# A change to a kernel

A Trainium2 kernel in raw Bass. Each change is traced through the code before it is run; then its result is given, and at the end why.

## The inputs

From the reference program:

~~~python
kernel_name = 'mk_adaln_attn_ffn_d1_seqx_r4_61bf44'
~~~

The reference program's inputs, by name, type and shape:

~~~text
x: float32 [32, 64, 256]
itok_B_0_7: int32 [32]
itok_B_0_8: int32 [32]
L0_cond_weight: float32 [8, 256, 256]
L0_cond_bias: float32 [8, 256]
L0_attn_Wq: float32 [256, 256]
L0_attn_bq: float32 [256]
L0_attn_Wk: float32 [256, 256]
L0_attn_bk: float32 [256]
L0_attn_Wv: float32 [256, 256]
L0_attn_bv: float32 [256]
L0_attn_Wo: float32 [256, 256]
L0_attn_bo: float32 [256]
L0_attn_alpha: float32 [16, 5]
L0_attn_phi: float32 [16, 5]
L0_attn_temperature: float32 [1]
L0_attn_gamma: float32 [256]
L0_attn_beta: float32 [256]
L0_cond2_W1: float32 [10, 256, 64]
L0_cond2_b1: float32 [10, 64]
L0_cond2_W2: float32 [10, 64, 256]
L0_cond2_b2: float32 [10, 256]
L0_cond2_gamma: float32 [10, 256]
L0_cond2_beta: float32 [10, 256]
L0_ffn_wf: float32 [256, 256]
L0_ffn_uf: float32 [256, 256]
L0_ffn_bf: float32 [256]
L0_ffn_wi: float32 [256, 256]
L0_ffn_ui: float32 [256, 256]
L0_ffn_bi: float32 [256]
L0_ffn_wc: float32 [256, 256]
L0_ffn_uc: float32 [256, 256]
L0_ffn_bc: float32 [256]
L0_ffn_wo: float32 [256, 256]
L0_ffn_uo: float32 [256, 256]
L0_ffn_bo: float32 [256]
L0_ffn_in_c: float32 [256]
~~~

## The kernel

This version passes the check below. Parts that the changes do not touch are left out, as marked.

~~~python
import math
from contextlib import ExitStack
import concourse.bass as bass
from concourse import mybir
P = 128
F32 = mybir.dt.float32
I32 = mybir.dt.int32
ALU = mybir.AluOpType
ACT = mybir.ActivationFunctionType
B, L, D = 32, 64, 256
KC = D // P
H, HD = 16, 16
GB = 8
NG = B // GB
NT = GB * L
HC = H // KC
NP = H // 2
PC = NP // KC
TB = 2
TC = GB // TB
NTILE = KC * TC
A = 64
NF = 5
FREQS = (31.0, 37.0, 41.0, 43.0, 47.0)
NSUB, NLANG = 8, 10
EPS_LN, EPS_W = 1e-5, 1e-10
GATES = 3
WC_COLS = KC * D + KC
WA_COLS = KC * A + 3 * KC
W2_COLS = D + 1
TURN_BITS = 20
TURN = float(1 << TURN_BITS)
PI_LOW = 3.1415925
ROUND = 1.5 * 2.0 ** 23
TWO_PI_HI = 6.28125
TWO_PI_LO = 2 * math.pi - TWO_PI_HI
C_BQ, C_BK, C_BO, C_GAMMA, C_BETA, C_BOUT = 0, 2, 4, 6, 8, 10
C_TEMP, C_EPS = 12, 13
C_ALPHA = 14
C_PHI = C_ALPHA + NP * NF
C_COLS = C_PHI + NP * NF
LINKS = 11
REC_SLOT = 5
UNITS = 2 * NF + 1
WEIGHTED_AT = {1: 4, 4: 5, 7: 6}
TILE_AT = {1: 0, 2: 1, 3: 2, 4: 3}
SINES_AT = {1: 6, 4: 7, 6: 8}
WEIGHTS_AT = {2: 5, 5: 6, 7: 7}
def wait(eng, sem, value):
    if not (isinstance(value, int) and value <= 0):
        eng.wait_ge(sem, value)
def build(nc, x_in, ids_in, small_in, cond_in, down_in, up_in, wq_in, wk_in, wv_in, bv_in, wo_in,
          gate_w_in, gate_u_in, gate_b_in, c0_in, c0t_in, wout_in, uout_in, eye_in, out):
    with ExitStack() as ctx:
        def sb(name, shape, dt=F32):
            return ctx.enter_context(nc.sbuf_tensor(name, shape, dt))
        def pb(name, shape, dt=F32):
            return ctx.enter_context(nc.psum_tensor(name, shape, dt))
        def sem(name):
            return ctx.enter_context(nc.semaphore(name))
        ids = sb("ids", [1, 2 * B], I32)
        small = sb("small", [P, C_COLS])
# ... lines 63 to 66 left out
        wo = sb("wo", [P, KC, D])
# ... lines 68 to 71 left out
        uout = sb("uout", [P, KC, D])
        eye = sb("eye", [P, P])
        mean_w = sb("mean_w", [P, P])
        pair_ones = sb("pair_ones", [P, 32])
        qs = sb("qs", [P, 4])
        bqs = sb("bqs", [P, KC])
        phase = sb("phase", [P, NP * NF])
# ... lines 79 to 89 left out
        rden = sb("rden", [P, NT])
        xr = sb("xr", [P, KC, NT])
        wa = sb("wa", [P, GB, WA_COLS])
        w2 = sb("w2", [A, GB, W2_COLS])
        oT = sb("oT", [P, KC, NT])
        sq = sb("sq", [P, KC, NT])
        rstd = sb("rstd", [P, NT])
        x1g = sb("x1g", [P, KC, NT])
        hT = sb("hT", [A, GB, L])
        zT = sb("zT", [P, KC, NT])
        x1_dram = nc.dram_tensor("x1_kept", (NG, P, KC, NT), F32, kind="Internal").ap()
        x1_all = qm[:].rearrange("p c b u k n -> p (c b u k n)").rearrange("p (o g n) -> p o g n", o=2, g=NG)[:, 0]
        go_all = sb("go_all", [P, NG, KC, NT])
        cst = sb("cst", [P, P])
        cT = sb("cT", [P, KC, L])
        pre = sb("pre", [P, GATES * P])
        gat = sb("gat", [P, GATES * P])
# ... lines 107 to 109 left out
        pr = pb("pr", [P, KC, NT])
# ... lines 111 to 113 left out
        pgate = pb("pgate", [P, NT])
        pgates = (pgate[:, 0:GATES * P], pr[:, 0, 0:GATES * P])
        pct = pr[:, 1, 0:P]
        small_in_s, front_in, attention_in, rest_in = sem("small_in"), sem("front_in"), sem("attention_in"), sem("rest_in")
        ids_s, setup_pool, setup_dve = sem("ids_loaded"), sem("setup_pool"), sem("setup_dve")
        setup_link, rest_link = sem("setup_link"), sem("rest_link")
        x_loaded, wc_loaded, xr_loaded, wa_loaded = sem("x_loaded"), sem("wc_loaded"), sem("xr_loaded"), sem("wa_loaded")
# ... lines 121 to 126 left out
        score_part, score_ready, w_ready = sem("score_part"), sem("score_ready"), sem("w_ready")
        pv_done, att_part, att_ready = sem("pv_done"), sem("att_part"), sem("att_ready")
        o_done, o_ready = sem("o_done"), sem("o_ready")
        mean_done, dev_ready, sq_ready = sem("mean_done"), sem("dev_ready"), sem("sq_ready")
        var_done, std_ready = sem("var_done"), sem("std_ready")
        x1_ready, x1_kept, down_done, h_ready = sem("x1_ready"), sem("x1_kept"), sem("down_done"), sem("h_ready")
        up_done, x2_ready, z_ready = sem("up_done"), sem("x2_ready"), sem("z_ready")
        go_done, go_kept = sem("go_done"), sem("go_kept")
        gate_done, pre_ready, gate_ready, cell = sem("gate_done"), sem("pre_ready"), sem("gate_ready"), sem("cell")
        c_ready, ct_done, ct_ready = sem("c_ready"), sem("ct_done"), sem("ct_ready")
# ... lines 137 to 140 left out
        attention_consts = ((wv, wv_in), (bv, bv_in), (wo, wo_in), (eye, eye_in))
        rest_consts = ((wout, wout_in), (gate_w, gate_w_in), (gate_u, gate_u_in), (gate_b, gate_b_in), (cst, c0_in),
                       (cT, c0t_in), (uout, uout_in))
        block = ctx.enter_context(nc.Block())
        def scal(col):
            return small[:, col:col + 1]
        def by_batch(ap):
            return ap.rearrange("p (b n) -> p b n", b=GB)
        def rounds(eng, step, first=True):
            if first:
                step(0, rest=False, attention=True, front=True)
# ... lines 152 to 156 left out
        def _(sp):
            def load_front(g):
                sp.dma_start(xg[:], x_in[bass.ds(g, 1)].rearrange("a p c n -> p (a c) n")).then_inc(x_loaded, 16)
                for b in range(GB):
                    s = sp.value_load(ids[0:1, bass.ds(g * GB + b, 1)], min_val=0, max_val=NSUB - 1)
                    sp.dma_start(wc[:, b, :], cond_in[bass.ds(s, 1)].rearrange("a p n -> p (a n)")).then_inc(wc_loaded, 16)
            def load_rest(g):
                sp.dma_start(xr[:], x_in[bass.ds(g, 1)].rearrange("a p c n -> p (a c) n")).then_inc(xr_loaded, 16)
                for b in range(GB):
                    s = sp.value_load(ids[0:1, bass.ds(g * GB + (B + b), 1)], min_val=0, max_val=NLANG - 1)
                    sp.dma_start(wa[:, b, :], down_in[bass.ds(s, 1)].rearrange("a p n -> p (a n)")).then_inc(wa_loaded, 16)
                    sp.dma_start(w2[:, b, :], up_in[bass.ds(s, 1)].rearrange("a p n -> p (a n)")).then_inc(wa_loaded, 16)
            def spread_q(g):
                sp.wait_ge(q_ready, g + 1)
                for c in range(KC):
                    for h in range(HC):
                        r = slice(HD * h, HD * h + HD)
                        sp.dma_start(qm[r, c, :, h % 2, h // 2, :], by_batch(qT[r, c, :])).then_inc(qm_loaded[c], 16)
            sp.dma_start(ids[:, :], ids_in).then_inc(ids_s, 16)
            sp.dma_start(small[:], small_in).then_inc(small_in_s, 16)
            sp.wait_ge(ids_s, 16)
            load_front(0)
            for consts, loaded in ((front_consts, front_in), (attention_consts, attention_in), (rest_consts, rest_in)):
                for dst, src in consts:
                    sp.dma_start(dst[:], src).then_inc(loaded, 16)
            sp.wait_ge(setup_pool, 6)
            spread_q(0)
            def step(i, rest, attention, front):
                if front:
                    sp.wait_ge(y_ready, i + 1)
                    load_front(i + 1)
                if rest:
                    sp.wait_ge(rest_free, i)
                    load_rest(i - 1)
                if front:
                    spread_q(i + 1)
            rounds(sp, step)
            sp.wait_ge(s_done, NG * NTILE)
            sp.wait_ge(x1_kept, 16 * NG)
            sp.dma_start(x1_all.rearrange("p g (c n) -> p g c n", c=KC), x1_dram.rearrange("g p c n -> p g c n")).then_inc(x1_loaded, 16)
            with sp.Fori(0, NG) as g:
                sp.wait_ge(tail_out, g + 1)
                sp.dma_start(out[bass.ds(g, 1)].rearrange("a p c n -> p (a c) n"),
                             go_all[:, bass.ds(g, 1), :, :].rearrange("p a c n -> p (a c) n")).then_inc(stored, 16)
            sp.wait_ge(stored, 16 * NG)
        @block.gpsimd
        def _(pool):
            pool.memset(qm[:], 0.0).then_inc(setup_pool, 1)
            pool.memset(mean_w[:], 1.0 / D).then_inc(setup_pool, 1)
            pool.memset(pair_ones[:], 0.0).then_inc(setup_pool, 1)
            pool.memset(vz[:], 0.0).then_inc(setup_pool, 1)
            pool.wait_ge(setup_pool, 4)
            pool.memset(pair_ones[0:L, 0:HD], 1.0).then_inc(setup_pool, 1)
            pool.memset(pair_ones[L:P, HD:2 * HD], 1.0).then_inc(setup_pool, 1)
            pool.wait_ge(setup_pool, 6)
            pool.sem_inc(rest_free, 1)
            with pool.Fori(0, NG) as g:
                pool.wait_ge(x1_ready, g + 1)
                pool.dma_start(x1_dram[bass.ds(g, 1)].rearrange("a p c n -> p (a c) n"), x1g[:]).then_inc(x1_kept, 16)
        @block.tensor
        def _(pe):
            def project(dst, w, src):
                for oc in range(KC):
                    for kc in range(KC):
                        mm = pe.matmul(dst[:, oc, :], w[:, kc, oc * P:(oc + 1) * P], src[:, kc, :],
                                       start=(kc == 0), stop=(kc == KC - 1))
                return mm
            def average(dst, src):
                for kc in range(KC):
                    mm = pe.matmul(dst, mean_w[:, :], src[:, kc, :], start=(kc == 0), stop=(kc == KC - 1))
                return mm
            def condition(g, batches):
                if batches[0] == 0:
                    pe.wait_ge(x_loaded, g * 16 + 16)
                    pe.wait_ge(wc_loaded, g * (16 * GB) + 16 * GB)
                for b in batches:
                    for oc in range(KC):
                        for kc in range(KC):
                            mm = pe.matmul(pf[:, oc, b * L:(b + 1) * L], wc[:, b, kc * D + oc * P:kc * D + (oc + 1) * P],
                                           xg[:, kc, b * L:(b + 1) * L], start=(kc == 0), stop=(kc == KC - 1))
                if batches[-1] == GB - 1:
                    mm.then_inc(cond_done, 1)
            def queries(g):
                pe.wait_ge(y_ready, g + 1)
                project(pf, wq, yT).then_inc(q_done, 1)
            def keys(g):
                pe.wait_ge(q_ready, g + 1)
                project(pf, wk, yT).then_inc(k_done, 1)
            def values(g):
                pe.wait_ge(k_ready, g + 1)
                pvw = pf[:].rearrange("p c (b n) -> p (c b) n", n=P)
                for b in range(GB):
                    for kc in range(KC):
                        for u in range(2):
                            mm = pe.matmul(pvw[u * L:(u + 1) * L, b, :], yT[:, kc, b * L:(b + 1) * L], wv[:, kc, u, :],
                                           start=(kc == 0), stop=(kc == KC - 1))
                mm.then_inc(v_done, 1)
            def scores(g, tiles):
                for t in tiles:
                    c = t // TC
                    if t % TC == 0:
                        pe.wait_ge(k_ready, g + 1)
                        pe.wait_ge(qm_loaded[c], g * (16 * HC) + 16 * HC)
                    wait(pe, s_copied, g * NTILE + t)
                    for n in range(TB):
                        b = (t % TC) * TB + n
                        for u in range(2):
                            mm = pe.matmul(ps[u * L:(u + 1) * L, n * PC * L:(n + 1) * PC * L],
                                           kT[:, c, b * L:(b + 1) * L], qm[:, c, b, u, :, :], start=True, stop=True)
                    mm.then_inc(s_done, 1)
            def weighted(g, p):
                m = slice(32 * (p % PC), 32 * (p % PC) + 32)
                pe.wait_ge(w_ready, g * NP + (p + 1))
                if p == 0:
                    pe.wait_ge(v_ready, g + 1)
                if p % PC == 0:
                    wait(pe, att_ready, g * KC + p // PC)
                for b in range(GB):
                    pe.matmul(pnum[m, b * L:(b + 1) * L], vz[:, b, p, :], sc[:, p, b, :], start=True, stop=True)
                pe.matmul(pden[m, :], pair_ones[:, :], sc[:, p, :, :], start=True, stop=True).then_inc(pv_done, 1)
            def output_projection(g):
                pe.wait_ge(att_ready, g * KC + KC)
                project(pr, wo, att).then_inc(o_done, 1)
            def mean(g, n):
                pe.wait_ge((o_ready, x2_ready)[n], g + 1)
                average(pr[:, 0, :], oT).then_inc(mean_done, 1)
            def variance(g, n):
                pe.wait_ge(sq_ready, g * 2 + (n + 1))
                average(pr[:, 1, :], sq).then_inc(var_done, 1)
            def adapter_down(g):
                pe.wait_ge(x1_ready, g + 1)
                pe.wait_ge(wa_loaded, g * (32 * GB) + 32 * GB)
                for b in range(GB):
                    for kc in range(KC):
                        mm = pe.matmul(pr[0:A, 0, b * L:(b + 1) * L], wa[:, b, kc * A:(kc + 1) * A],
                                       x1g[:, kc, b * L:(b + 1) * L], start=(kc == 0), stop=(kc == KC - 1))
                mm.then_inc(down_done, 1)
            def adapter_up(g):
                pe.wait_ge(h_ready, g + 1)
                for b in range(GB):
                    for oc in range(KC):
                        mm = pe.matmul(pr[:, oc, b * L:(b + 1) * L], w2[:, b, oc * P:(oc + 1) * P], hT[:, b, :],
                                       start=True, stop=True)
                mm.then_inc(up_done, 1)
            def input_gates(g, t):
                for kc in range(KC):
                    for u in range(2):
                        pe.matmul(pgates[t % 2][u * L:(u + 1) * L, :], zT[:, kc, t * L:(t + 1) * L],
                                  gate_w[:, kc, u, :], start=(kc == 0), stop=False)
            def state_gates(g, t):
                wait(pe, ct_ready, g * GB + t)
                for kc in range(KC):
                    for u in range(2):
                        mm = pe.matmul(pgates[t % 2][u * L:(u + 1) * L, :], cT[:, kc, :], gate_u[:, kc, u, :],
                                       start=False, stop=(kc == KC - 1))
                mm.then_inc(gate_done, 1)
            def state_transposed(g, t):
                pe.wait_ge(c_ready, g * GB + (t + 1))
                pe.transpose(pct, cst[:, :], eye[:, :]).then_inc(ct_done, 1)
            def output_part(g):
                project(pf, wout, zT).then_inc(go_done, 1)
            condition(0, range(GB))
            pe.wait_ge(front_in, 16 * len(front_consts))
            queries(0)
            keys(0)
            scores(0, range(TC))
            pe.wait_ge(attention_in, 16 * len(attention_consts))
            pe.wait_ge(setup_pool, 6)
            def step(i, rest, attention, front):
                r, a, f = i - 1, i, i + 1
                half = GB // 2
                if rest:
                    pe.wait_ge(rest_in, 16 * len(rest_consts))
                if rest:
                    weighted(r, NP - 1)
# ... lines 332 to 336 left out
                if attention:
                    scores(a, range(TC + TC // 2, NTILE))
                if rest:
                    mean(r, 0)
                if front:
                    pe.wait_ge(v_ready, a + 1)
                    condition(f, range(half))
                if rest:
                    variance(r, 0)
                if front:
                    condition(f, range(half, GB))
                if attention:
# ... lines 349 to 357 left out
                if front:
                    keys(f)
                if rest:
                    mean(r, 1)
                if attention:
                    weighted(a, 2)
                if rest:
                    variance(r, 1)
                if attention:
                    weighted(a, 3)
                if rest:
                    pe.wait_ge(z_ready, r + 1)
                    input_gates(r, 0)
                for t in range(GB):
# ... lines 372 to 393 left out
        def _(act):
            def queries(g):
                act.wait_ge(q_done, g + 1)
                for c in range(KC):
                    op = act.activation(qT[:, c, :], pf[:, c, :], ACT.Identity, scale=qs[:, 0:1], bias=bqs[:, c:c + 1])
                op.then_inc(q_ready, 1)
            def keys(g):
                act.wait_ge(k_done, g + 1)
                for c in range(KC):
                    op = act.activation(kT[:, c, :], pf[:, c, :], ACT.Identity, bias=scal(C_BK + c))
                op.then_inc(k_ready, 1)
            def copy_scores(g, tiles):
                for t in tiles:
                    c, b = t // TC, (t % TC) * TB
                    act.wait_ge(s_done, g * NTILE + (t + 1))
                    act.activation(sc[:, c * PC:(c + 1) * PC, b:b + TB, :].rearrange("p k b n -> p b k n"),
                                   ps[:, :].rearrange("p (b k n) -> p b k n", b=TB, k=PC), ACT.Copy).then_inc(s_copied, 1)
            def sines(g, p):
                act.wait_ge(angle_ready, g * NP + (p + 1))
                a = ang[:, p % 2, :, :].rearrange("p f n -> p (f n)")
                act.activation(a.bitcast(F32), a, ACT.Sin, scale=2 * PI_LOW / TURN, bias=qs[:, 3:4]).then_inc(sine_ready, 1)
            def weights(g, p):
                act.wait_ge(score_ready, g * NP + (p + 1))
                w = sc[:, p, :, :].rearrange("p b n -> p (b n)")
                act.activation(w, w, ACT.Sigmoid).then_inc(w_ready, 1)
            def output_bias(g):
                act.wait_ge(o_done, g + 1)
                for c in range(KC):
                    op = act.activation(oT[:, c, :], pr[:, c, :], ACT.Identity, bias=scal(C_BO + c))
                op.then_inc(o_ready, 1)
            def squares(g, n):
                act.wait_ge(dev_ready, g * 2 + (n + 1))
                act.activation(sq[:], oT[:], ACT.Square).then_inc(sq_ready, 1)
            def deviation(g, n):
                act.wait_ge(var_done, g * 2 + (n + 1))
                act.activation(rstd[:, :], pr[:, 1, :], ACT.Sqrt, bias=scal(C_EPS)).then_inc(std_ready, 1)
            def keep_output_part(g):
                act.wait_ge(go_done, g + 1)
                act.activation(go_all[:, bass.ds(g, 1), :, :].rearrange("p a c n -> p (a c n)"),
                               pf[:].rearrange("p c n -> p (c n)"), ACT.Copy).then_inc(go_kept, 1)
            def gates(g, t):
                act.wait_ge(pre_ready, g * GB + (t + 1))
                act.activation(gat[:, 0:2 * P], pre[:, 0:2 * P], ACT.Sigmoid).then_inc(gate_ready, 1)
                act.activation(gat[:, 2 * P:3 * P], pre[:, 2 * P:3 * P], ACT.Tanh).then_inc(gate_ready, 1)
            act.wait_ge(small_in_s, 16)
            act.wait_ge(setup_dve, 1)
            queries(0)
            keys(0)
            copy_scores(0, range(TC))
            sines(0, 0)
            def step(i, rest, attention, front):
                r, a, f = i - 1, i, i + 1
                for s in range(REC_SLOT):
                    if rest and s == 4:
                        deviation(r, 1)
                    if attention:
                        sines(a, s + 1)
                    if attention and s == 0:
                        copy_scores(a, range(TC, TC + TC // 2))
                    if rest and s == 0:
                        output_bias(r)
                    if attention and s == 0:
                        copy_scores(a, range(TC + TC // 2, NTILE))
                    if rest and s == 1:
                        squares(r, 0)
                        deviation(r, 0)
                    if front and s == 2:
                        queries(f)
                    if front and s == 3:
                        keys(f)
                    if rest and s == 3:
                        squares(r, 1)
                    if attention:
                        weights(a, s)
                for t in range(GB):
                    if rest:
                        gates(r, t)
                        if t == 0:
                            keep_output_part(r)
                    if front and t in TILE_AT:
                        copy_scores(f, [TILE_AT[t]])
                    s = SINES_AT.get(t)
                    if s is not None and attention and s < NP:
                        sines(a, s)
                    if s == NP and front:
                        sines(f, 0)
                    if attention and t in WEIGHTS_AT:
                        weights(a, WEIGHTS_AT[t])
            rounds(act, step)
            act.wait_ge(hoc_done, 1)
            for c in range(KC):
                act.activation(hoc[:, c, :], pr[:, c, 0:L], ACT.Identity, bias=scal(C_BOUT + c)).then_inc(hoc_ready, 1)
# ... lines 486 to 490 left out
        def _(dve):
            done = [0]
            def setup(ins):
                done[0] += 1
                ins.then_inc(setup_link, 1)
                dve.wait_ge(setup_link, done[0])
            dve.wait_ge(small_in_s, 16)
            setup(dve.scalar_tensor_tensor(out=qs[:, 1:2], in0=scal(C_TEMP), scalar=-1.0, in1=scal(C_TEMP), op0=ALU.mult,
                                           op1=ALU.max))
# ... lines 500 to 511 left out
            dve.tensor_scalar(phase[:, :], phase[:, :], TURN / (2 * math.pi), TURN / 2, ALU.mult,
                              ALU.add).then_inc(setup_dve, 1)
            dve.wait_ge(setup_dve, 1)
            dve.wait_ge(setup_pool, 6)
            def conditioned(g):
                dve.wait_ge(cond_done, g + 1)
                for c in range(KC):
                    bias = wc[:, :, KC * D + c:KC * D + c + 1].to_broadcast([P, GB, L])
                    op = dve.tensor_tensor(by_batch(yT[:, c, :]), by_batch(pf[:, c, :]), bias, ALU.add)
                op.then_inc(y_ready, 1)
            def values(g):
                dve.wait_ge(v_done, g + 1)
                vw = pf[:].rearrange("p c (b k d) -> p (c b) k d", k=NP, d=HD)
                for u in range(2):
                    r = slice(u * L, (u + 1) * L)
                    bias = bv[r, :].rearrange("p (o k d) -> p o k d", o=1, d=HD).to_broadcast([L, GB, NP, HD])
                    op = dve.tensor_tensor(vz[r, :, :, u * HD:(u + 1) * HD], vw[r], bias, ALU.add)
                op.then_inc(v_ready, 1)
# ... lines 530 to 538 left out
            def angles(g, p):
                for f in range(NF):
                    angle(g, p, f)
            def wrap(g, p):
                dve.wait_ge(angle_raw, g * (NP * NF) + NF * (p + 1))
                a = ang[:, p % 2, :, :].rearrange("p f n -> p (f n)")
                dve.tensor_scalar(a, a, (1 << TURN_BITS) - 1, None, ALU.bitwise_and).then_inc(angle_ready, 1)
# ... lines 546 to 560 left out
            def divided(g, c):
                n = g * (2 * KC) + 2 * c
                dve.wait_ge(pv_done, g * NP + PC * (c + 1))
                dve.tensor_scalar(rden[:, :], pden[:, :], EPS_W, None, ALU.add).then_inc(att_part, 1)
                dve.wait_ge(att_part, n + 1)
                dve.reciprocal(rden[:, :], rden[:, :]).then_inc(att_part, 1)
                dve.wait_ge(att_part, n + 2)
                dve.tensor_tensor(att[:, c, :], pnum[:, :], rden[:, :], ALU.mult).then_inc(att_ready, 1)
                dve.wait_ge(att_ready, g * KC + (c + 1))
            links = [0]
            def link(g, ins):
                links[0] += 1
                ins.then_inc(rest_link, 1)
                dve.wait_ge(rest_link, g * LINKS + links[0])
            def less_mean(g, n):
                dve.wait_ge(mean_done, g * 2 + (n + 1))
                for c in range(KC):
                    op = dve.tensor_tensor(oT[:, c, :], oT[:, c, :], pr[:, 0, :], ALU.subtract)
                op.then_inc(dev_ready, 1)
            def reciprocal_deviation(g, n):
                dve.wait_ge(dev_ready, g * 2 + (n + 1))
                dve.wait_ge(std_ready, g * 2 + (n + 1))
                link(g, dve.reciprocal(rstd[:, :], rstd[:, :]))
            def residual(g):
                reciprocal_deviation(g, 0)
                dve.wait_ge(xr_loaded, g * 16 + 16)
                for c in range(KC):
                    link(g, dve.scalar_tensor_tensor(out=oT[:, c, :], in0=oT[:, c, :], scalar=scal(C_GAMMA + c),
                                                     in1=rstd[:, :], op0=ALU.mult, op1=ALU.mult))
                for c in range(KC):
                    op = dve.scalar_tensor_tensor(out=x1g[:, c, :], in0=oT[:, c, :], scalar=scal(C_BETA + c),
                                                  in1=xr[:, c, :], op0=ALU.add, op1=ALU.add)
                op.then_inc(x1_ready, 1)
            def hidden(g):
                dve.wait_ge(down_done, g + 1)
                link(g, dve.tensor_tensor(hT[:], by_batch(pr[0:A, 0, :]), w2[:, :, D:D + 1].to_broadcast([A, GB, L]), ALU.add))
                dve.tensor_scalar(hT[:], hT[:], 0.0, None, ALU.max).then_inc(h_ready, 1)
            def of_language(c, k):
                col = KC * A + KC * k + c
                return wa[:, :, col:col + 1].to_broadcast([P, GB, L])
            def adapted(g):
                dve.wait_ge(up_done, g + 1)
                dve.wait_ge(x1_ready, g + 1)
                for c in range(KC):
                    link(g, dve.tensor_tensor(oT[:, c, :], x1g[:, c, :], pr[:, c, :], ALU.add))
                for c in range(KC):
                    op = dve.tensor_tensor(by_batch(oT[:, c, :]), by_batch(oT[:, c, :]), of_language(c, 0), ALU.add)
                op.then_inc(x2_ready, 1)
                dve.wait_ge(x2_ready, g + 1)
            def modulated(g):
                reciprocal_deviation(g, 1)
                for c in range(KC):
                    link(g, dve.tensor_tensor(oT[:, c, :], oT[:, c, :], rstd[:, :], ALU.mult))
                for c in range(KC):
                    link(g, dve.tensor_tensor(by_batch(oT[:, c, :]), by_batch(oT[:, c, :]), of_language(c, 1), ALU.mult))
                for c in range(KC):
                    op = dve.tensor_tensor(by_batch(zT[:, c, :]), by_batch(oT[:, c, :]), of_language(c, 2), ALU.add)
                op.then_inc(z_ready, 1)
                dve.wait_ge(z_ready, g + 1)
                dve.wait_ge(x1_kept, g * 16 + 16)
                dve.sem_inc(rest_free, 1)
            def gate_sum(g, t):
                dve.wait_ge(gate_done, g * GB + (t + 1))
                dve.tensor_tensor(pre[:, :], pgates[t % 2], gate_b[:, :], ALU.add).then_inc(pre_ready, 1)
            def cell_step(g, t):
                dve.wait_ge(gate_ready, g * (2 * GB) + (2 * t + 1))
                dve.tensor_tensor(fc[:, 0, :], gat[:, 0:P], cst[:, :], ALU.mult).then_inc(cell, 1)
                dve.wait_ge(gate_ready, g * (2 * GB) + (2 * t + 2))
                dve.tensor_tensor(fc[:, 1, :], gat[:, P:2 * P], gat[:, 2 * P:3 * P], ALU.mult).then_inc(cell, 1)
                dve.wait_ge(cell, g * (2 * GB) + (2 * t + 2))
                dve.tensor_tensor(cst[:, :], fc[:, 0, :], fc[:, 1, :], ALU.add).then_inc(c_ready, 1)
            def state_copy(g, t):
                dve.wait_ge(ct_done, g * GB + (t + 1))
                dve.tensor_copy(cT[:].rearrange("p c n -> p (c n)"), pct).then_inc(ct_ready, 1)
            conditioned(0)
            angles(0, 0)
            wrap(0, 0)
            def step(i, rest, attention, front):
                r, a, f = i - 1, i, i + 1
                links[0] = 0
                for s in range(REC_SLOT):
                    if attention:
                        angles(a, s + 1)
                        wrap(a, s + 1)
                    if rest and s == 0:
                        divided(r, KC - 1)
                    if rest and s == 1:
                        less_mean(r, 0)
                    if attention and s == 1:
                        values(a)
                    if front and s == 2:
                        conditioned(f)
                    if rest and s == 2:
                        residual(r)
                    if rest and s == 3:
                        adapted(r)
                    if attention and s == 4:
                        divided(a, 0)
                    if attention:
                        for k in range(NF - 1):
                            add_sine(a, s, k)
                    if rest and s == 2:
                        hidden(r)
                    if rest and s == 3:
                        less_mean(r, 1)
                    if rest and s == 4:
                        modulated(r)
                    if attention:
                        add_sine(a, s, NF - 1)
                for n in range(UNITS * (NP - REC_SLOT)):
                    s, k = REC_SLOT + n // UNITS, n % UNITS
                    t, part = n // 4, n % 4
                    if rest and t < GB:
                        if part == 0:
                            gate_sum(r, t)
                        if part == 2:
                            cell_step(r, t)
                        if part == 3:
                            state_copy(r, t)
                    if k <= NF and s + 1 < NP and attention:
                        next_angles(a, s + 1, k)
                    if k <= NF and s + 1 == NP and front:
                        next_angles(f, 0, k)
                    if k > NF and attention:
                        add_sine(a, s, k - NF - 1)
                assert not rest or links[0] == LINKS, links[0]
# ... lines 687 to 697 left out
_OUT = (NG, P, KC, NT)
def kernel(**inputs):
# ... lines 700 to 703 left out
    def chunked(w):
        o, i = w.shape
        return w.T.reshape(i // P, P, o).transpose(1, 0, 2)
    def cols(v):
        return v.reshape(KC, P).T
# ... lines 709 to 714 left out
    small = np.concatenate([cols(a["L0_attn_bq"]), cols(a["L0_attn_bk"]), cols(a["L0_attn_bo"]), cols(a["L0_attn_gamma"]),
                            cols(a["L0_attn_beta"]), cols(a["L0_ffn_bo"]), np.broadcast_to(rows, (P, rows.size)),
                            by_pair(a["L0_attn_alpha"]), by_pair(a["L0_attn_phi"])], axis=1)
    cond = a["L0_cond_weight"].transpose(0, 2, 1).reshape(NSUB, KC, P, D).transpose(0, 2, 1, 3).reshape(NSUB, P, KC * D)
    cond = np.concatenate([cond, a["L0_cond_bias"].reshape(NSUB, KC, P).transpose(0, 2, 1)], axis=2)
    down = a["L0_cond2_W1"].reshape(NLANG, KC, P, A).transpose(0, 2, 1, 3).reshape(NLANG, P, KC * A)
    down = np.concatenate([down] + [a["L0_cond2_" + n].reshape(NLANG, KC, P).transpose(0, 2, 1) for n in ("b2", "gamma", "beta")], axis=2)
    up = np.concatenate([a["L0_cond2_W2"], a["L0_cond2_b1"][:, :, None]], axis=2)
    wv = chunked(a["L0_attn_Wv"]).reshape(P, KC, NP, 2, HD).transpose(0, 1, 3, 2, 4).reshape(P, KC, 2, P)
    bv = a["L0_attn_bv"].reshape(NP, 2, HD).transpose(1, 0, 2).reshape(2, 1, P)
    def gate_cols(ws):
        w = np.stack([chunked(w).reshape(P, KC, 2, P) for w in ws], axis=3)
        return w.reshape(P, KC, 2, GATES * P)
# ... lines 728 to 741 left out
    for name, v in arrays.items():
        v = np.ascontiguousarray(v)
        feeds[f"in_{name}"] = v
        args.append(nc.dram_tensor(f"in_{name}", v.shape, mybir.dt.from_np(v.dtype), kind="ExternalInput").ap())
    args.append(nc.dram_tensor("out_t", _OUT, F32, kind="ExternalOutput").ap())
# ... lines 747 to 751 left out
~~~

## The check

Each version is built for the chip and then run in the instruction-level simulator with its race detector on. The run must end, and the outputs must be finite and agree with the reference within bounds. A version can fail by a data race, a semaphore race, a deadlock, NaN or inf, wrong values, a read of memory that it has not written, or a refusal by the build. The simulator fills memory that was never written with NaN and refuses most reads of bytes that still belong to an earlier tile. The race detector takes semaphore waits and drains, with what follows from them, as order. Queue order serves between TensorE's matmuls and transposes, except in the row-tile case below; on another engine it does not order a compute instruction's write after an earlier compute instruction's read, whatever the distance. It also counts as data races, when nothing orders them, two engines on one PSUM bank and 32-partition quadrant, reads included; two matmuls from different row tiles of one tiling mode into one bank and quadrant; and two Pool instructions in which different Q7 cores both read or both write the same 16 partitions, the cores being counted from each operand's start partition. A wait on an engine's compute instruction covers its earlier compute instructions. Most reads of SBUF or PSUM bytes last written under another tensor's name are refused, padding included.

## Change 1, to the kernel above

~~~diff
--- before.py
+++ after.py
@@ -28,6 +28,8 @@
 WC_COLS = KC * D + KC
 WA_COLS = KC * A + 3 * KC
 W2_COLS = D + 1
+A1 = A + 1
+NCK = 4
 TURN_BITS = 20
 TURN = float(1 << TURN_BITS)
 PI_LOW = 3.1415925
@@ -39,7 +41,7 @@
 C_ALPHA = 14
 C_PHI = C_ALPHA + NP * NF
 C_COLS = C_PHI + NP * NF
-LINKS = 11
+LINKS = 7
 REC_SLOT = 5
 UNITS = 2 * NF + 1
 WEIGHTED_AT = {1: 4, 4: 5, 7: 6}
@@ -72,6 +74,11 @@
         uout = sb("uout", [P, KC, D])
         eye = sb("eye", [P, P])
         mean_w = sb("mean_w", [P, P])
+        centre = sb("centre", [P, KC, D])
+        pick = sb("pick", [P, NCK, P])
+        wo_mean = sb("wo_mean", [P, KC])
+        bo = sb("bo", [P, KC])
+        up_mean = sb("up_mean", [A1, NLANG])
         pair_ones = sb("pair_ones", [P, 32])
         qs = sb("qs", [P, 4])
         bqs = sb("bqs", [P, KC])
@@ -90,16 +97,18 @@
         rden = sb("rden", [P, NT])
         xr = sb("xr", [P, KC, NT])
         wa = sb("wa", [P, GB, WA_COLS])
-        w2 = sb("w2", [A, GB, W2_COLS])
+        w2 = sb("w2", [A1, GB, W2_COLS])
         oT = sb("oT", [P, KC, NT])
         sq = sb("sq", [P, KC, NT])
-        rstd = sb("rstd", [P, NT])
+        dev = sb("dev", [P, P])
         x1g = sb("x1g", [P, KC, NT])
-        hT = sb("hT", [A, GB, L])
+        hT = sb("hT", [A1, GB, L])
         zT = sb("zT", [P, KC, NT])
         x1_dram = nc.dram_tensor("x1_kept", (NG, P, KC, NT), F32, kind="Internal").ap()
         x1_all = qm[:].rearrange("p c b u k n -> p (c b u k n)").rearrange("p (o g n) -> p o g n", o=2, g=NG)[:, 0]
         go_all = sb("go_all", [P, NG, KC, NT])
+        up_dram = nc.dram_tensor("up_centred", (NLANG, A1, W2_COLS), F32, kind="Internal").ap()
+        up_all = go_all[0:A1].rearrange("p g c n -> p (g c n)")[:, 0:NLANG * W2_COLS].rearrange("p (l n) -> p l n", l=NLANG)
         cst = sb("cst", [P, P])
         cT = sb("cT", [P, KC, L])
         pre = sb("pre", [P, GATES * P])
@@ -127,10 +136,12 @@
         score_part, score_ready, w_ready = sem("score_part"), sem("score_ready"), sem("w_ready")
         pv_done, att_part, att_ready = sem("pv_done"), sem("att_part"), sem("att_ready")
         o_done, o_ready = sem("o_done"), sem("o_ready")
-        mean_done, dev_ready, sq_ready = sem("mean_done"), sem("dev_ready"), sem("sq_ready")
-        var_done, std_ready = sem("var_done"), sem("std_ready")
+        sq_part, sq_ready, scaled_part = sem("sq_part"), sem("sq_ready"), sem("scaled_part")
+        var_done, std_ready, dev_ready, spread_done = sem("var_done"), sem("std_ready"), sem("dev_ready"), sem("spread_done")
+        up_in_s, up_centred, up_kept, bo_mean = sem("up_in"), sem("up_centred"), sem("up_kept"), sem("bo_mean")
+        centred = sem("centred")
         x1_ready, x1_kept, down_done, h_ready = sem("x1_ready"), sem("x1_kept"), sem("down_done"), sem("h_ready")
-        up_done, x2_ready, z_ready = sem("up_done"), sem("x2_ready"), sem("z_ready")
+        up_done, z_ready = sem("up_done"), sem("z_ready")
         go_done, go_kept = sem("go_done"), sem("go_kept")
         gate_done, pre_ready, gate_ready, cell = sem("gate_done"), sem("pre_ready"), sem("gate_ready"), sem("cell")
         c_ready, ct_done, ct_ready = sem("c_ready"), sem("ct_done"), sem("ct_ready")
@@ -165,7 +176,7 @@
                 for b in range(GB):
                     s = sp.value_load(ids[0:1, bass.ds(g * GB + (B + b), 1)], min_val=0, max_val=NLANG - 1)
                     sp.dma_start(wa[:, b, :], down_in[bass.ds(s, 1)].rearrange("a p n -> p (a n)")).then_inc(wa_loaded, 16)
-                    sp.dma_start(w2[:, b, :], up_in[bass.ds(s, 1)].rearrange("a p n -> p (a n)")).then_inc(wa_loaded, 16)
+                    sp.dma_start(w2[:, b, :], up_dram[bass.ds(s, 1)].rearrange("a p n -> p (a n)")).then_inc(wa_loaded, 16)
             def spread_q(g):
                 sp.wait_ge(q_ready, g + 1)
                 for c in range(KC):
@@ -176,16 +187,18 @@
             sp.dma_start(small[:], small_in).then_inc(small_in_s, 16)
             sp.wait_ge(ids_s, 16)
             load_front(0)
+            sp.dma_start(up_all, up_in.rearrange("l p n -> p l n")).then_inc(up_in_s, 16)
             for consts, loaded in ((front_consts, front_in), (attention_consts, attention_in), (rest_consts, rest_in)):
                 for dst, src in consts:
                     sp.dma_start(dst[:], src).then_inc(loaded, 16)
-            sp.wait_ge(setup_pool, 6)
+            sp.wait_ge(setup_pool, 9 + NCK)
             spread_q(0)
             def step(i, rest, attention, front):
                 if front:
                     sp.wait_ge(y_ready, i + 1)
                     load_front(i + 1)
                 if rest:
+                    sp.wait_ge(up_kept, 16)
                     sp.wait_ge(rest_free, i)
                     load_rest(i - 1)
                 if front:
@@ -209,7 +222,17 @@
             pool.memset(pair_ones[0:L, 0:HD], 1.0).then_inc(setup_pool, 1)
             pool.memset(pair_ones[L:P, HD:2 * HD], 1.0).then_inc(setup_pool, 1)
             pool.wait_ge(setup_pool, 6)
+            pool.memset(pick[:], 0.0).then_inc(setup_pool, 1)
+            pool.memset(centre[:], -1.0 / D).then_inc(setup_pool, 1)
+            pool.wait_ge(setup_pool, 6 + 2)
+            pool.memset(hT[A:A1, :, :], 1.0).then_inc(setup_pool, 1)
+            for j in range(NCK):
+                pool.wait_ge(setup_pool, 6 + 3 + j)
+                pool.memset(pick[32 * j:32 * j + 1, j, :], 1.0).then_inc(setup_pool, 1)
+            pool.wait_ge(setup_pool, 9 + NCK)
             pool.sem_inc(rest_free, 1)
+            pool.wait_ge(up_centred, 1)
+            pool.dma_start(up_dram.rearrange("l p n -> p l n"), up_all).then_inc(up_kept, 16)
             with pool.Fori(0, NG) as g:
                 pool.wait_ge(x1_ready, g + 1)
                 pool.dma_start(x1_dram[bass.ds(g, 1)].rearrange("a p c n -> p (a c) n"), x1g[:]).then_inc(x1_kept, 16)
@@ -220,10 +243,6 @@
                     for kc in range(KC):
                         mm = pe.matmul(dst[:, oc, :], w[:, kc, oc * P:(oc + 1) * P], src[:, kc, :],
                                        start=(kc == 0), stop=(kc == KC - 1))
-                return mm
-            def average(dst, src):
-                for kc in range(KC):
-                    mm = pe.matmul(dst, mean_w[:, :], src[:, kc, :], start=(kc == 0), stop=(kc == KC - 1))
                 return mm
             def condition(g, batches):
                 if batches[0] == 0:
@@ -277,26 +296,37 @@
             def output_projection(g):
                 pe.wait_ge(att_ready, g * KC + KC)
                 project(pr, wo, att).then_inc(o_done, 1)
-            def mean(g, n):
-                pe.wait_ge((o_ready, x2_ready)[n], g + 1)
-                average(pr[:, 0, :], oT).then_inc(mean_done, 1)
             def variance(g, n):
                 pe.wait_ge(sq_ready, g * 2 + (n + 1))
-                average(pr[:, 1, :], sq).then_inc(var_done, 1)
+                for kc in range(KC):
+                    for j in range(NCK):
+                        mm = pe.matmul(pgate[32 * j:32 * j + 32, NT - P:NT], mean_w[:, 0:32], sq[:, kc, j * P:(j + 1) * P],
+                                       start=(kc == 0), stop=(kc == KC - 1))
+                mm.then_inc(var_done, 1)
+            def spread(g, n):
+                pe.wait_ge(dev_ready, g * 2 + (n + 1))
+                for j in range(NCK):
+                    mm = pe.matmul(pgate[:, j * P:(j + 1) * P], pick[:, j, :], dev[:, :], start=True, stop=True)
+                mm.then_inc(spread_done, 1)
             def adapter_down(g):
                 pe.wait_ge(x1_ready, g + 1)
                 pe.wait_ge(wa_loaded, g * (32 * GB) + 32 * GB)
                 for b in range(GB):
                     for kc in range(KC):
-                        mm = pe.matmul(pr[0:A, 0, b * L:(b + 1) * L], wa[:, b, kc * A:(kc + 1) * A],
+                        mm = pe.matmul(pgate[0:A, b * L:(b + 1) * L], wa[:, b, kc * A:(kc + 1) * A],
                                        x1g[:, kc, b * L:(b + 1) * L], start=(kc == 0), stop=(kc == KC - 1))
                 mm.then_inc(down_done, 1)
+                pe.wait_ge(o_ready, g + 1)
+                for oc in range(KC):
+                    for kc in range(KC):
+                        pe.matmul(pr[:, oc, :], centre[:, kc, oc * P:(oc + 1) * P], x1g[:, kc, :],
+                                  start=(kc == 0), stop=(kc == KC - 1))
             def adapter_up(g):
                 pe.wait_ge(h_ready, g + 1)
                 for b in range(GB):
                     for oc in range(KC):
                         mm = pe.matmul(pr[:, oc, b * L:(b + 1) * L], w2[:, b, oc * P:(oc + 1) * P], hT[:, b, :],
-                                       start=True, stop=True)
+                                       start=False, stop=True, skip_group_check=True)
                 mm.then_inc(up_done, 1)
             def input_gates(g, t):
                 for kc in range(KC):
@@ -315,13 +345,19 @@
                 pe.transpose(pct, cst[:, :], eye[:, :]).then_inc(ct_done, 1)
             def output_part(g):
                 project(pf, wout, zT).then_inc(go_done, 1)
+            pe.wait_ge(small_in_s, 16)
+            pe.wait_ge(setup_pool, 2)
+            for c in range(KC):
+                mm = pe.matmul(pr[:, 0, 0:1], mean_w[:, :], scal(C_BO + c), start=(c == 0), stop=(c == KC - 1))
+            mm.then_inc(bo_mean, 1)
             condition(0, range(GB))
             pe.wait_ge(front_in, 16 * len(front_consts))
             queries(0)
             keys(0)
             scores(0, range(TC))
             pe.wait_ge(attention_in, 16 * len(attention_consts))
-            pe.wait_ge(setup_pool, 6)
+            pe.wait_ge(centred, 1)
+            pe.wait_ge(setup_pool, 9 + NCK)
             def step(i, rest, attention, front):
                 r, a, f = i - 1, i, i + 1
                 half = GB // 2
@@ -337,12 +373,12 @@
                 if attention:
                     scores(a, range(TC + TC // 2, NTILE))
                 if rest:
-                    mean(r, 0)
+                    variance(r, 0)
                 if front:
                     pe.wait_ge(v_ready, a + 1)
                     condition(f, range(half))
                 if rest:
-                    variance(r, 0)
+                    spread(r, 0)
                 if front:
                     condition(f, range(half, GB))
                 if attention:
@@ -358,11 +394,11 @@
                 if front:
                     keys(f)
                 if rest:
-                    mean(r, 1)
+                    variance(r, 1)
                 if attention:
                     weighted(a, 2)
                 if rest:
-                    variance(r, 1)
+                    spread(r, 1)
                 if attention:
                     weighted(a, 3)
                 if rest:
@@ -419,14 +455,19 @@
             def output_bias(g):
                 act.wait_ge(o_done, g + 1)
                 for c in range(KC):
-                    op = act.activation(oT[:, c, :], pr[:, c, :], ACT.Identity, bias=scal(C_BO + c))
+                    op = act.activation(sq[:, c, :], pr[:, c, :], ACT.Square, bias=bo[:, c:c + 1])
+                op.then_inc(sq_ready, 1)
+                for c in range(KC):
+                    op = act.activation(oT[:, c, :], pr[:, c, :], ACT.Identity, bias=bo[:, c:c + 1])
                 op.then_inc(o_ready, 1)
-            def squares(g, n):
-                act.wait_ge(dev_ready, g * 2 + (n + 1))
-                act.activation(sq[:], oT[:], ACT.Square).then_inc(sq_ready, 1)
+            def squares(g):
+                act.wait_ge(up_done, g + 1)
+                act.activation(sq[:, 0, :], pr[:, 0, :], ACT.Square).then_inc(sq_part, 1)
+                act.wait_ge(scaled_part, g + 1)
+                act.activation(sq[:, 1, :], pr[:, 1, :], ACT.Square).then_inc(sq_ready, 1)
             def deviation(g, n):
                 act.wait_ge(var_done, g * 2 + (n + 1))
-                act.activation(rstd[:, :], pr[:, 1, :], ACT.Sqrt, bias=scal(C_EPS)).then_inc(std_ready, 1)
+                act.activation(dev[:, :], pgate[:, NT - P:NT], ACT.Sqrt, bias=scal(C_EPS)).then_inc(std_ready, 1)
             def keep_output_part(g):
                 act.wait_ge(go_done, g + 1)
                 act.activation(go_all[:, bass.ds(g, 1), :, :].rearrange("p a c n -> p (a c n)"),
@@ -455,14 +496,13 @@
                     if attention and s == 0:
                         copy_scores(a, range(TC + TC // 2, NTILE))
                     if rest and s == 1:
-                        squares(r, 0)
                         deviation(r, 0)
                     if front and s == 2:
                         queries(f)
                     if front and s == 3:
                         keys(f)
                     if rest and s == 3:
-                        squares(r, 1)
+                        squares(r)
                     if attention:
                         weights(a, s)
                 for t in range(GB):
@@ -512,7 +552,24 @@
             dve.tensor_scalar(phase[:, :], phase[:, :], TURN / (2 * math.pi), TURN / 2, ALU.mult,
                               ALU.add).then_inc(setup_dve, 1)
             dve.wait_ge(setup_dve, 1)
-            dve.wait_ge(setup_pool, 6)
+            dve.wait_ge(setup_pool, 9 + NCK)
+            def centred_weights():
+                dve.wait_ge(bo_mean, 1)
+                dve.tensor_tensor(bo[:, :], small[:, C_BO:C_BO + KC], pr[:, 0, 0:1].to_broadcast([P, KC]), ALU.subtract)
+                dve.wait_ge(attention_in, 16 * len(attention_consts))
+                setup(dve.reduce_sum(wo_mean[:, :], wo[:], axis=mybir.AxisListType.X))
+                setup(dve.tensor_scalar(wo_mean[:, :], wo_mean[:, :], 1.0 / D, None, ALU.mult))
+                for c in range(KC):
+                    dve.tensor_scalar(wo[:, c, :], wo[:, c, :], wo_mean[:, c:c + 1], None, ALU.subtract)
+                for c in range(KC):
+                    setup(dve.tensor_scalar(centre[:, c, c * P:(c + 1) * P], eye[:, :], -1.0 / D, None, ALU.add))
+                dve.wait_ge(up_in_s, 16)
+                setup(dve.reduce_sum(up_mean[:, :], up_all[:, :, 0:D], axis=mybir.AxisListType.X))
+                setup(dve.tensor_scalar(up_mean[:, :], up_mean[:, :], 1.0 / D, None, ALU.mult))
+                setup(dve.tensor_tensor(up_all[:, :, 0:D], up_all[:, :, 0:D],
+                                        up_mean[:, :].rearrange("p (l o) -> p l o", o=1).to_broadcast([A1, NLANG, D]), ALU.subtract))
+                dve.sem_inc(up_centred, 1)
+                dve.sem_inc(centred, 1)
             def conditioned(g):
                 dve.wait_ge(cond_done, g + 1)
                 for c in range(KC):
@@ -572,47 +629,38 @@
                 links[0] += 1
                 ins.then_inc(rest_link, 1)
                 dve.wait_ge(rest_link, g * LINKS + links[0])
-            def less_mean(g, n):
-                dve.wait_ge(mean_done, g * 2 + (n + 1))
-                for c in range(KC):
-                    op = dve.tensor_tensor(oT[:, c, :], oT[:, c, :], pr[:, 0, :], ALU.subtract)
-                op.then_inc(dev_ready, 1)
             def reciprocal_deviation(g, n):
-                dve.wait_ge(dev_ready, g * 2 + (n + 1))
                 dve.wait_ge(std_ready, g * 2 + (n + 1))
-                link(g, dve.reciprocal(rstd[:, :], rstd[:, :]))
+                dve.reciprocal(dev[:, :], dev[:, :]).then_inc(dev_ready, 1)
             def residual(g):
-                reciprocal_deviation(g, 0)
+                dve.wait_ge(spread_done, g * 2 + 1)
+                dve.wait_ge(o_ready, g + 1)
                 dve.wait_ge(xr_loaded, g * 16 + 16)
                 for c in range(KC):
                     link(g, dve.scalar_tensor_tensor(out=oT[:, c, :], in0=oT[:, c, :], scalar=scal(C_GAMMA + c),
-                                                     in1=rstd[:, :], op0=ALU.mult, op1=ALU.mult))
+                                                     in1=pgate[:, :], op0=ALU.mult, op1=ALU.mult))
                 for c in range(KC):
                     op = dve.scalar_tensor_tensor(out=x1g[:, c, :], in0=oT[:, c, :], scalar=scal(C_BETA + c),
                                                   in1=xr[:, c, :], op0=ALU.add, op1=ALU.add)
                 op.then_inc(x1_ready, 1)
             def hidden(g):
                 dve.wait_ge(down_done, g + 1)
-                link(g, dve.tensor_tensor(hT[:], by_batch(pr[0:A, 0, :]), w2[:, :, D:D + 1].to_broadcast([A, GB, L]), ALU.add))
-                dve.tensor_scalar(hT[:], hT[:], 0.0, None, ALU.max).then_inc(h_ready, 1)
+                link(g, dve.tensor_tensor(hT[0:A], by_batch(pgate[0:A, :]), w2[0:A, :, D:D + 1].to_broadcast([A, GB, L]), ALU.add))
+                dve.tensor_scalar(hT[0:A], hT[0:A], 0.0, None, ALU.max).then_inc(h_ready, 1)
             def of_language(c, k):
                 col = KC * A + KC * k + c
                 return wa[:, :, col:col + 1].to_broadcast([P, GB, L])
-            def adapted(g):
+            def scaled(g):
                 dve.wait_ge(up_done, g + 1)
-                dve.wait_ge(x1_ready, g + 1)
-                for c in range(KC):
-                    link(g, dve.tensor_tensor(oT[:, c, :], x1g[:, c, :], pr[:, c, :], ALU.add))
-                for c in range(KC):
-                    op = dve.tensor_tensor(by_batch(oT[:, c, :]), by_batch(oT[:, c, :]), of_language(c, 0), ALU.add)
-                op.then_inc(x2_ready, 1)
-                dve.wait_ge(x2_ready, g + 1)
+                dve.wait_ge(wa_loaded, g * (32 * GB) + 32 * GB)
+                link(g, dve.tensor_tensor(by_batch(oT[:, 1, :]), by_batch(pr[:, 1, :]), of_language(1, 1), ALU.mult))
+                dve.sem_inc(scaled_part, 1)
+                dve.wait_ge(sq_part, g + 1)
+                link(g, dve.tensor_tensor(by_batch(oT[:, 0, :]), by_batch(pr[:, 0, :]), of_language(0, 1), ALU.mult))
             def modulated(g):
-                reciprocal_deviation(g, 1)
-                for c in range(KC):
-                    link(g, dve.tensor_tensor(oT[:, c, :], oT[:, c, :], rstd[:, :], ALU.mult))
-                for c in range(KC):
-                    link(g, dve.tensor_tensor(by_batch(oT[:, c, :]), by_batch(oT[:, c, :]), of_language(c, 1), ALU.mult))
+                dve.wait_ge(spread_done, g * 2 + 2)
+                for c in range(KC):
+                    link(g, dve.tensor_tensor(oT[:, c, :], oT[:, c, :], pgate[:, :], ALU.mult))
                 for c in range(KC):
                     op = dve.tensor_tensor(by_batch(zT[:, c, :]), by_batch(oT[:, c, :]), of_language(c, 2), ALU.add)
                 op.then_inc(z_ready, 1)
@@ -633,6 +681,7 @@
                 dve.wait_ge(ct_done, g * GB + (t + 1))
                 dve.tensor_copy(cT[:].rearrange("p c n -> p (c n)"), pct).then_inc(ct_ready, 1)
             conditioned(0)
+            centred_weights()
             angles(0, 0)
             wrap(0, 0)
             def step(i, rest, attention, front):
@@ -645,7 +694,7 @@
                     if rest and s == 0:
                         divided(r, KC - 1)
                     if rest and s == 1:
-                        less_mean(r, 0)
+                        reciprocal_deviation(r, 0)
                     if attention and s == 1:
                         values(a)
                     if front and s == 2:
@@ -653,16 +702,16 @@
                     if rest and s == 2:
                         residual(r)
                     if rest and s == 3:
-                        adapted(r)
+                        scaled(r)
                     if attention and s == 4:
                         divided(a, 0)
+                    if rest and s == 4:
+                        reciprocal_deviation(r, 1)
                     if attention:
                         for k in range(NF - 1):
                             add_sine(a, s, k)
                     if rest and s == 2:
                         hidden(r)
-                    if rest and s == 3:
-                        less_mean(r, 1)
                     if rest and s == 4:
                         modulated(r)
                     if attention:
@@ -720,6 +769,7 @@
     down = a["L0_cond2_W1"].reshape(NLANG, KC, P, A).transpose(0, 2, 1, 3).reshape(NLANG, P, KC * A)
     down = np.concatenate([down] + [a["L0_cond2_" + n].reshape(NLANG, KC, P).transpose(0, 2, 1) for n in ("b2", "gamma", "beta")], axis=2)
     up = np.concatenate([a["L0_cond2_W2"], a["L0_cond2_b1"][:, :, None]], axis=2)
+    up = np.concatenate([up, np.pad(a["L0_cond2_b2"], ((0, 0), (0, 1)))[:, None, :]], axis=1)
     wv = chunked(a["L0_attn_Wv"]).reshape(P, KC, NP, 2, HD).transpose(0, 1, 3, 2, 4).reshape(P, KC, 2, P)
     bv = a["L0_attn_bv"].reshape(NP, 2, HD).transpose(1, 0, 2).reshape(2, 1, P)
     def gate_cols(ws):
~~~

### Trace

1. The diff, in order.
   - Constants: A1 = 65, NCK = 4, LINKS 11 to 7.
   - Buffers: `centre`, `pick`, `wo_mean`, `bo`, `up_mean`, `dev` added; `rstd` removed; `w2`, `hT` grow to 65 partitions; `up_dram` in DRAM; `up_all` is a view of `go_all`.
   - Semaphores: `mean_done` and `x2_ready` go; `sq_part`, `scaled_part`, `spread_done`, `up_in_s`, `up_centred`, `up_kept`, `bo_mean`, `centred` come.
   - SP: stages `up_in`, waits `up_kept`, loads `w2` from `up_dram`.
   - Pool: memsets of `pick`, `centre`, `hT[A:A1]`; one DMA to `up_dram`.
   - PE: `average`/`mean` removed, `variance` into `pgate` by quadrant, `spread`, `adapter_down` to `pgate` plus centring into `pr`, `adapter_up` accumulating, a bias mean at the start, and a new order in `step`.
   - ACT: `output_bias` also squares; `squares` in two halves; `deviation` reads `pgate`.
   - DVE: `centred_weights`, `scaled`, shorter `modulated`, `reciprocal_deviation` moved in `step`.
   - Host: a b2 row appended to `up`.

2. Pool setup. Six old increments, then `pick` and `centre` (8), `hT` (9), four `pick` rows (13). 9 + NCK = 13 agrees. The memsets that start at 64, 0, 32, 64, 96 are each preceded by a wait for the previous one.

3. Staging. Is `up_all` overwritten while the DMA reads it? It takes 10 * 257 = 2570 of 4096 elements. ACT first writes `go_all` after `go_done`, which descends from `z_ready`, `wa_loaded` and SP's `sp.wait_ge(up_kept, 16)`. That wait also orders the DRAM reads after the write.

4. `centred_weights`. `bo` and the two `wo` writes have no semaphore of their own, but later `setup` waits on the same engine cover them before `dve.sem_inc(centred, 1)`. PE waits `centred` before it reads `wo` or `centre`, and ACT reads `bo` after `o_done`. The bias mean in `pr` comes from PE's first matmuls, so `bo_mean` cannot block. The diagonal block is `eye` + (-1/256) by `ALU.add`, which is I - 1/D. The `wo` mean is over the outputs, which is the free axis of `wo`.

5. Accumulation in `pr`. The centring matmul with kc = 0 has `start=True` over a whole bank and all quadrants, so all bits are set; kc = 1 adds; `adapter_up` with `start=False` adds again. The Trainium skill's PSUM page states that a write without `first_mm` adds where the bit is set. b2 arrives through row 64 of `w2` and the 1.0 row of `hT`.

6. `variance`. Four groups are open at once in bank `pgate`, one per quadrant 0, 32, 64, 96. The same PSUM page says that groups in different quadrants of one bank are independent. All 128 rows of columns 384 to 511 are written, so ACT's read is of written data. `pick[32j, j, :]` then selects `dev` row 32j for columns 128j to 128j+127: the shapes and values fit.

7. Bank sharing. In `scaled`, DVE reads bank 1 of `pr` while ACT squares bank 0; `scaled_part` and `sq_part` make them swap. `pgate` passes from PE to ACT (`var_done`), then by `std_ready` and `dev_ready` to PE, then DVE (`spread_done`), then PE (`x1_ready`), each with a wait.

8. LINKS: residual 2, hidden 1, scaled 2, modulated 2, so 7. The assertion in DVE's `step` holds.

9. The moved waits, first norm, step i = 1 (r = 0, a = 1). PE `variance(0,0)` needs `sq_ready` 1 from ACT `output_bias` at s = 0. ACT `deviation(0,0)` at s = 1 gives `std_ready` 1. DVE `reciprocal_deviation(r, 0)` at s = 1 gives `dev_ready` 1, before `values(a)`. PE then passes `v_ready`, does half of `condition`, and `spread(0,0)`. DVE at s = 2 takes `conditioned(f)` and `residual`. No cycle here.

10. Second norm, up to the variance. `hidden` at s = 2 gives `h_ready`; `adapter_up` gives `up_done`; DVE `scaled(r)` and ACT `squares(r)` at s = 3 give `sq_ready` 2. PE `variance(0,1)` comes after `keys(f)`, whose `q_ready` comes from ACT s = 2. ACT at s = 4 runs `deviation(r, 1)` first, giving `std_ready` 2.

11. Does the new order on PE agree with DVE's at s = 4? PE's order is `variance(r, 1)`, `weighted(a, 2)`, `spread(r, 1)`, `weighted(a, 3)`. `spread(0,1)` starts with `pe.wait_ge(dev_ready, g * 2 + (n + 1))`, which needs 2; only 1 has been given.
   DVE's order at s = 4 is `divided(a, 0)` and only then `reciprocal_deviation(r, 1)`, the sole remaining source of `dev_ready` 2.
   `divided(1, 0)` has `dve.wait_ge(pv_done, g * NP + PC * (c + 1))`. NP = 8 and PC = 4, so it needs 12.

12. Could `pv_done` reach 12 earlier? `weighted` adds one per call. After `weighted(r, NP - 1)` of group 0 it stands at 8; `weighted` for a = 1 with p = 0, 1, 2 brings it to 11. The twelfth is `weighted(a, 3)`, printed after `spread(r, 1)` on the same queue; `WEIGHTED_AT` gives only 4, 5 and 6, and p = 7 belongs to the next step. Part of `step` is left out, but even a hidden extra call for p = 3 would not fit the printed count.
   So PE waits for DVE's reciprocal, DVE waits for PE's `weighted(1,3)`, and neither can move. Before the change `variance(r, 1)` in that slot depended on `less_mean(r, 1)` at s = 3, ahead of `divided`, so the cycle is new.

13. Does step 0 avoid it? With `rest=False` neither `spread` nor the reciprocal is issued, so step 0 runs. The first step with both rest and attention meets the cycle on every schedule.

14. Weighing. Steps 2 to 10 show no race, no unwritten read and no illegal operand ahead of that point. The cycle in steps 11 and 12 depends only on program order and counts. The forecast is a hang in step 1, with PE at `dev_ready` 2 and DVE at `pv_done` 12.

Verdict before the run: it deadlocks (chance of passing: 3 in 100).

### Result

The version deadlocked.

~~~text
DeadlockException: Deadlock detected!
simulate(): machine quiescent with 42 timeline(s) still parked — deadlock:
  core 0 I-1648: parked on SemWait { wait: SyncWait { sync_type: semaphore, id: 142, ant_name: Some("dev_ready"), wait_mode: sem_ge_reg, wait_value: None, wait_reg: Some("PE_tmp_1462") }, receive_overhead_ns: 29 }
  core 0 I-2479: parked on SemWait { wait: SyncWait { sync_type: semaphore, id: 130, ant_name: Some("score_ready"), wait_mode: sem_ge_reg, wait_value: None, wait_reg: Some("Activation_tmp_2411") }, receive_overhead_ns: 8 }
  core 0 I-3142: parked on SemWait { wait: SyncWait { sync_type: semaphore, id: 132, ant_name: Some("pv_done"), wait_mode: sem_ge_reg, wait_value: None, wait_reg: Some("DVE_tmp_3111") }, receive_overhead_ns: 7 }
[cut]
~~~

## Trying a fix

Steps 11 and 12 found it: I-1648 is PE at `dev_ready` (2), I-3142 is DVE at `pv_done` (12). I-2479, Activation at `score_ready`, likely waits behind DVE. The repair must issue `reciprocal_deviation(r, 1)` before `divided(a, 0)`, keeping PE's new order.

~~~diff
--- before.py
+++ after.py
@@ -704,8 +704,8 @@
                     if rest and s == 3:
                         scaled(r)
+                    if rest and s == 4:
+                        reciprocal_deviation(r, 1)
                     if attention and s == 4:
                         divided(a, 0)
-                    if rest and s == 4:
-                        reciprocal_deviation(r, 1)
                     if attention:
                         for k in range(NF - 1):
~~~

`std_ready` 2 needs only `variance(r, 1)` and ACT's `deviation(r, 1)`, both issued ahead of anything that needs `divided(a, 0)`. The reciprocal then frees `spread(r, 1)` and `weighted(a, 3)`, which brings `pv_done` to 12. LINKS and all semaphore totals stay. The remaining risk is a race or a wrong value in the second norm or the later recurrence, which the hang hid; the handovers of `pgate`, `pr` and `dev` all look ordered. Chance of passing: 83 in 100.

The patched version passed the check.

The patched version passes, so the reordered slot clears the hang, and no race or wrong value was hidden behind it in the check; it was not run on a chip. The patch cures the fault and keeps every part of the change, adding no wait. It gives up only the placing of `divided(a, 0)` ahead of the reciprocal. Issuing `spread(r, 1)` after `weighted(a, 3)` on PE would also break the cycle; no run tried it. The forecast's order before `variance(r, 1)` rests partly on left-out lines of PE's `step`.

## Why change 1 failed

The rule comes from the code: waits on two in-order instruction streams form a cycle when each engine waits for an instruction queued behind the other's wait. Before the change, PE's wait in this place was on `sq_ready`, from ACT's `squares(r, 1)`, which needed only `less_mean(r, 1)` of DVE's slot s == 3, ahead of `divided(a, 0)`. The Trainium skill names an unsatisfiable set of semaphore waits as a usual cause of hangs, so a chip would hang too (not run).

The trace in hindsight. Steps 11 and 12 decided it, and they hold: the recount gives 8 + 4 = 12 and 8 + 3 = 11. Step 12 takes the calls for p = 0 and p = 1 from lines left out of `step`, and says that part is left out; the message prints no values, but the parked waits fit the count. The pass of the patched version, which differs only in this order, shows that the staging, accumulation and bank sharing of steps 2 to 8 raise nothing in the check.

To carry over. When a change makes one engine wait for another's result ahead of calls that a wait of the other engine counts, list both queues in order. Check that the other engine issues the result before its own wait, or that the counted calls come before the new wait.
